# Layer-0 edge aggregation: odd edge tiles summed by a single fp32 matmul in place of the high/low float32r pair

A Trainium2 kernel in raw Bass, reviewed for correctness before it was run.

## The reference

~~~python
import numpy as np
import jax
import jax.numpy as jnp
def _softmax(x, axis=-1):
    return jax.nn.softmax(x, axis=axis)
def _gelu(x):
    return jax.nn.gelu(x, approximate=True)
def _silu(x):
    return jax.nn.silu(x)
def _sigmoid(x):
    return jax.nn.sigmoid(x)
def _layernorm(x, axis=-1, eps=1e-05):
    m = jnp.mean(x, axis=axis, keepdims=True)
    v = jnp.var(x, axis=axis, keepdims=True)
    return (x - m) / jnp.sqrt(v + eps)
def _scatter_add(tgt, idx, src, axis=0):
    return tgt.at[idx].add(src)
def _segment_sum(src, seg, n):
    return jax.ops.segment_sum(src, seg, n)
kernel_name = 'mk_gnn_resnorm_d2_gnn_r8_bdb2ae'
def setup_inputs(seed: int=0):
    np.random.seed(seed)
    _w = jnp.asarray
    def _rec_inputs():
        import jax
        import jax.numpy as jnp
        _gk = jax.random.key(seed)
        x = -0.0002117 + 1 * jax.random.normal(jax.random.fold_in(_gk, 1), (1250, 512), jnp.float32)
        _s = jax.random.randint(jax.random.fold_in(_gk, 2), (10000,), 0, 1250, jnp.int32)
        _d = jax.random.randint(jax.random.fold_in(_gk, 3), (10000,), 0, 1250, jnp.int32)
        _loop = jnp.arange(1250, dtype=jnp.int32)
        src = jnp.concatenate([_s, _d, _loop])
        dst = jnp.concatenate([_d, _s, _loop])
        _o = jnp.argsort(dst, stable=True)
        src = src[_o]
        dst = dst[_o]
        edge_attr_128 = 0.000283511 + 1.00007 * jax.random.normal(jax.random.fold_in(_gk, 11), (21250, 128), jnp.float32)
        edge_attr_64 = -5.3897e-05 + 0.999841 * jax.random.normal(jax.random.fold_in(_gk, 12), (21250, 64), jnp.float32)
        return (x, src, dst, edge_attr_128, edge_attr_64)
    x, src, dst, edge_attr_128, edge_attr_64 = _rec_inputs()
    def _L0_gnn_setup():
        import jax, jax.numpy as jnp
        import numpy as np
        N, E, H, ED = (6250, 50000, 512, 64)
        BN_EPS = 1e-05
        def _bn(h, g, b):
            mu = jnp.mean(h, axis=0)
            var = jnp.mean(jnp.square(h - mu), axis=0)
            return (h - mu) * jax.lax.rsqrt(var + BN_EPS) * g + b
        key = jax.random.key(seed)
        ks = jax.random.split(key, 8)
        s = lambda d: 1.0 / np.sqrt(d)
        return {'x': jax.random.normal(ks[0], (N, H), jnp.float32), 'edge_attr': jax.random.normal(ks[1], (E, ED), jnp.float32), 'edge_index': jax.random.randint(ks[2], (2, E), 0, N, jnp.int32), 'W_e': jax.random.normal(ks[3], (ED, H), jnp.float32) * s(ED), 'b_e': jnp.zeros((H,), jnp.float32), 'W1': jax.random.normal(ks[4], (H, 2 * H), jnp.float32) * s(H), 'b1': jnp.zeros((2 * H,), jnp.float32), 'g1': jnp.ones((2 * H,), jnp.float32), 'beta1': jnp.zeros((2 * H,), jnp.float32), 'W2': jax.random.normal(ks[5], (2 * H, H), jnp.float32) * s(2 * H), 'b2': jnp.zeros((H,), jnp.float32), 'g2': jnp.ones((H,), jnp.float32), 'beta2': jnp.zeros((H,), jnp.float32), 'eps': jnp.zeros((), jnp.float32)}
    _L0_gnn_all = _L0_gnn_setup()
    _L0_gnn_in = {k: v for k, v in _L0_gnn_all.items() if k in ('W_e', 'b_e', 'W1', 'b1', 'g1', 'beta1', 'W2', 'b2', 'g2', 'beta2', 'eps')}
    del _L0_gnn_all
    def _L1_gnn_setup():
        import jax, jax.numpy as jnp
        import numpy as np
        N, E = (1250, 18750)
        HD, ED = (512, 128)
        BN_EPS = 1e-05
        key = jax.random.key(seed)
        ks = jax.random.split(key, 16)
        s = 0.02
        return {'h': jax.random.normal(ks[0], (N, HD), jnp.float32), 'edge_index': jax.random.randint(ks[1], (2, E), 0, N, jnp.int32), 'edge_attr': jax.random.normal(ks[2], (E, ED), jnp.float32), 'W1': jax.random.normal(ks[3], (HD, HD + ED), jnp.float32) * s, 'b1': jnp.zeros((HD,), jnp.float32), 'W2': jax.random.normal(ks[4], (HD, HD), jnp.float32) * s, 'b2': jnp.zeros((HD,), jnp.float32), 'W_ih': jax.random.normal(ks[5], (3 * HD, HD), jnp.float32) * s, 'W_hh': jax.random.normal(ks[6], (3 * HD, HD), jnp.float32) * s, 'b_ih': jnp.zeros((3 * HD,), jnp.float32), 'b_hh': jnp.zeros((3 * HD,), jnp.float32), 'gamma': jnp.ones((HD,), jnp.float32), 'beta': jnp.zeros((HD,), jnp.float32), 'run_mean': jnp.zeros((HD,), jnp.float32), 'run_var': jnp.ones((HD,), jnp.float32)}
    _L1_gnn_all = _L1_gnn_setup()
    _L1_gnn_in = {k: v for k, v in _L1_gnn_all.items() if k in ('W1', 'b1', 'W2', 'b2', 'W_ih', 'W_hh', 'b_ih', 'b_hh', 'gamma', 'beta', 'run_mean', 'run_var')}
    del _L1_gnn_all
    return {'x': x, 'src': src, 'dst': dst, 'edge_attr_128': edge_attr_128, 'edge_attr_64': edge_attr_64, 'L0_gnn_W_e': _L0_gnn_in['W_e'], 'L0_gnn_b_e': _L0_gnn_in['b_e'], 'L0_gnn_W1': _L0_gnn_in['W1'], 'L0_gnn_b1': _L0_gnn_in['b1'], 'L0_gnn_g1': _L0_gnn_in['g1'], 'L0_gnn_beta1': _L0_gnn_in['beta1'], 'L0_gnn_W2': _L0_gnn_in['W2'], 'L0_gnn_b2': _L0_gnn_in['b2'], 'L0_gnn_g2': _L0_gnn_in['g2'], 'L0_gnn_beta2': _L0_gnn_in['beta2'], 'L0_gnn_eps': _L0_gnn_in['eps'], 'L1_gnn_W1': _L1_gnn_in['W1'], 'L1_gnn_b1': _L1_gnn_in['b1'], 'L1_gnn_W2': _L1_gnn_in['W2'], 'L1_gnn_b2': _L1_gnn_in['b2'], 'L1_gnn_W_ih': _L1_gnn_in['W_ih'], 'L1_gnn_W_hh': _L1_gnn_in['W_hh'], 'L1_gnn_b_ih': _L1_gnn_in['b_ih'], 'L1_gnn_b_hh': _L1_gnn_in['b_hh'], 'L1_gnn_gamma': _L1_gnn_in['gamma'], 'L1_gnn_beta': _L1_gnn_in['beta'], 'L1_gnn_run_mean': _L1_gnn_in['run_mean'], 'L1_gnn_run_var': _L1_gnn_in['run_var']}
def reference(x, src, dst, edge_attr_128, edge_attr_64, L0_gnn_W_e, L0_gnn_b_e, L0_gnn_W1, L0_gnn_b1, L0_gnn_g1, L0_gnn_beta1, L0_gnn_W2, L0_gnn_b2, L0_gnn_g2, L0_gnn_beta2, L0_gnn_eps, L1_gnn_W1, L1_gnn_b1, L1_gnn_W2, L1_gnn_b2, L1_gnn_W_ih, L1_gnn_W_hh, L1_gnn_b_ih, L1_gnn_b_hh, L1_gnn_gamma, L1_gnn_beta, L1_gnn_run_mean, L1_gnn_run_var):
    import jax
    import jax.numpy as jnp
    def _L0_gnn_ref(x, edge_attr, edge_index, W_e, b_e, W1, b1, g1, beta1, W2, b2, g2, beta2, eps):
        import jax, jax.numpy as jnp
        import numpy as np
        N, E, H, ED = (6250, 50000, 512, 64)
        BN_EPS = 1e-05
        def _bn(h, g, b):
            mu = jnp.mean(h, axis=0)
            var = jnp.mean(jnp.square(h - mu), axis=0)
            return (h - mu) * jax.lax.rsqrt(var + BN_EPS) * g + b
        src, dst = (edge_index[0], edge_index[1])
        msg = jax.nn.relu(x[src] + edge_attr @ W_e + b_e)
        aggr = jax.ops.segment_sum(msg, dst, num_segments=x.shape[0])
        h = (1.0 + eps) * x + aggr
        h = jax.nn.silu(_bn(h @ W1 + b1, g1, beta1))
        h = h @ W2 + b2
        return jax.nn.silu(_bn(h, g2, beta2))
    def _L1_gnn_ref(h, edge_index, edge_attr, W1, b1, W2, b2, W_ih, W_hh, b_ih, b_hh, gamma, beta, run_mean, run_var):
        import jax, jax.numpy as jnp
        import numpy as np
        N, E = (1250, 18750)
        HD, ED = (512, 128)
        BN_EPS = 1e-05
        src, dst = (edge_index[0], edge_index[1])
        m_in = jnp.concatenate([h[src], edge_attr], axis=1)
        m = jax.nn.relu(m_in @ W1.T + b1) @ W2.T + b2
        agg = jax.ops.segment_sum(m, dst, num_segments=h.shape[0])
        gi = agg @ W_ih.T + b_ih
        gh = h @ W_hh.T + b_hh
        i_r, i_z, i_n = jnp.split(gi, 3, axis=1)
        h_r, h_z, h_n = jnp.split(gh, 3, axis=1)
        r = jax.nn.sigmoid(i_r + h_r)
        z = jax.nn.sigmoid(i_z + h_z)
        n = jnp.tanh(i_n + r * h_n)
        h_new = (1.0 - z) * n + z * h
        bn = gamma * (h_new - run_mean) * jax.lax.rsqrt(run_var + BN_EPS) + beta
        return h + bn
    edge_index = jnp.stack([src, dst])
    x = _layernorm(x + _L0_gnn_ref(x, edge_attr_64, edge_index, L0_gnn_W_e, L0_gnn_b_e, L0_gnn_W1, L0_gnn_b1, L0_gnn_g1, L0_gnn_beta1, L0_gnn_W2, L0_gnn_b2, L0_gnn_g2, L0_gnn_beta2, L0_gnn_eps), axis=-1)
    x = _layernorm(x + _L1_gnn_ref(x, edge_index, edge_attr_128, L1_gnn_W1, L1_gnn_b1, L1_gnn_W2, L1_gnn_b2, L1_gnn_W_ih, L1_gnn_W_hh, L1_gnn_b_ih, L1_gnn_b_hh, L1_gnn_gamma, L1_gnn_beta, L1_gnn_run_mean, L1_gnn_run_var), axis=-1)
    return x
_drawn_inputs = setup_inputs
def setup_inputs(seed=0):
    import zlib
    import numpy as np
    out = dict(_drawn_inputs(seed))
    spreads = {'L0_gnn_b_e': (0.0, 0.1),
     'L0_gnn_b1': (0.0, 0.8),
     'L0_gnn_g1': (1.0, 0.2),
     'L0_gnn_beta1': (0.0, 0.1),
     'L0_gnn_b2': (0.0, 0.8),
     'L0_gnn_g2': (1.0, 0.2),
     'L0_gnn_beta2': (0.0, 0.1),
     'L1_gnn_b1': (0.0, 0.1),
     'L1_gnn_b2': (0.0, 0.1),
     'L1_gnn_b_ih': (0.0, 0.456),
     'L1_gnn_b_hh': (0.0, 0.613),
     'L1_gnn_gamma': (1.0, 0.2),
     'L1_gnn_beta': (0.0, 0.1),
     'L1_gnn_run_mean': (0.0, 0.1),
     'L1_gnn_run_var': (1.0, 0.575)}
    factors = {}
    for name, (base, spread) in spreads.items():
        noise = np.random.default_rng([zlib.crc32(name.encode()), seed]).standard_normal(out[name].shape)
        drawn = base * np.exp(spread * noise) if base else spread * noise
        out[name] = jnp.asarray(drawn.astype(out[name].dtype))
    for name, factor in factors.items():
        out[name] = (out[name] * factor).astype(out[name].dtype)
    return out
~~~

## The kernel before

This version passed the check below.

Parts that the change does not touch are left out, as marked.

~~~python
from contextlib import ExitStack
import concourse.bass as bass
from concourse import mybir
F32 = mybir.dt.float32
F32R = mybir.dt.float32r
I32 = mybir.dt.int32
ALU = mybir.AluOpType
ACT = mybir.ActivationFunctionType
P = 128
N, E, D = 1250, 21250, 512
ED0, ED1 = 64, 128
H0 = 2 * D
EPS = 1e-5
KD = D // P
KH = H0 // P
GROUP = 12
JOIN = 1
TILES = -(-E // P)
GROUPS = -(-TILES // GROUP)
CHUNK = 4
CHUNKS = -(-TILES // CHUNK)
UNITS = -(-TILES // JOIN)
BLOCKS = -(-N // P)
RAW, EDGE_BANKS, MSG, HOT, RING = 8, 4, 4, 3, 3
LOW_LAG, SUM_LAG = 2 // JOIN, 4 // JOIN
FROM_X = 12
COPY_AFTER, TURN_AFTER, ADD_AFTER = 0, 1, 2
XB = 2
XQ = BLOCKS // XB
NODE_CHUNKS = [(0, 4 * P), (4 * P, 3 * P), (7 * P, N - 7 * P)]
COLS = {}
# ... lines 32 to 35 left out
NCOLS = sum(w for _, w in COLS.values())
KB = 1024
def rows_in(block):
    return min(P, N - block * P)
def blocks_of(q):
    at, w = NODE_CHUNKS[q]
    return range(at // P, -(-(at + w) // P))
def gnn_program(nc, x, src, dst, attr0, attr1, W_e, b_e, W1, W2, V1h, V1e, v_b1, V2, v_b2, Wg, cols, out):
    with ExitStack() as ctx:
# ... lines 45 to 47 left out
        def at(name, shape, dt, offset):
            return nc.alloc_sbuf_tensor_at(name, shape, dt, offset=offset)
        def sem(name):
            return ctx.enter_context(nc.semaphore(name))
        def psum(name, shape):
            return ctx.enter_context(nc.psum_tensor(name, shape, F32))
        small = [base]
        def keep(name, width, dt=F32, parts=P):
            t = at(name, [parts, width], dt, small[0])
            small[0] += -(-width * 4 // 64) * 64
            assert small[0] <= A0, name
            return t
        src_sb = keep("src_sb", TILES, I32)
        dst_i = keep("dst_i", TILES, I32)
# ... lines 62 to 84 left out
        def vec(name, k=0):
            return col[:, COLS[name][0] + k:COLS[name][0] + k + 1]
        W1_hi = at("W1_hi", [P, KD, H0], F32R, A0)
        W1_lo = at("W1_lo", [P, KD, H0], F32R, A0 + 16 * KB)
        W2_hi = at("W2_hi", [P, KH, D], F32R, A0 + 32 * KB)
        W2_lo = at("W2_lo", [P, KH, D], F32R, A0 + 48 * KB)
        W1_raw = at("W1_raw", [P, KD, H0], F32, A0 + 16 * KB)
        W2_raw = at("W2_raw", [P, KH, D], F32, A0 + 48 * KB)
        x_in = at("x_in", [P, BLOCKS, D], F32, A0 + 32 * KB)
        xb = at("xb", [P, BLOCKS, D], F32, B0 + 104 * KB)
        be_bc = at("be_bc", [P, D], F32, B0 + 124 * KB)
        iota_i = at("iota_i", [P, P], I32, B0 + 126 * KB)
        be_raw = at("be_raw", [1, D], F32, B0 + 127 * KB)
        be_hi = at("be_hi", [1, D], F32R, B0 + 129 * KB)
        be_lo = at("be_lo", [1, D], F32R, B0 + 131 * KB)
        agg = [at("agg0", [P, KD, N], F32, B0 + 20 * KB), at("agg1", [P, KD, N], F32, B0 + 20 * KB)]
        raw = [at("raw0", [P, RAW, D], F32, B0), at("raw1", [P, RAW, D], F32, B0 + 80 * KB)]
        attr = [at("attr0_sb", [P, RING, CHUNK * P], F32, B0 + 42 * KB),
                at("attr1_sb", [P, RING, CHUNK * P], F32, A0 + 20 * KB)]
        attr_hl = at("attr_hl", [P, RING, CHUNK * P], F32R, B0 + 48 * KB)
        attr_hi = at("attr_hi", [P, RING, CHUNK * P], F32R, B0)
        attr_lo = at("attr_lo", [P, RING, CHUNK * P], F32R, B0 + 6 * KB)
        E0, E1 = B0 + 68 * KB, A0 + 40 * KB
        msg_hi = [at("msg_hi0", [P, MSG, D], F32R, E0), at("msg_hi1", [P, MSG, D], F32R, E1)]
        msg_lo = [at("msg_lo0", [P, MSG, D], F32R, E0 + 8 * KB), at("msg_lo1", [P, MSG, D], F32R, E1 + 8 * KB)]
        hot = [at("hot0", [P, HOT, CHUNK, P], F32R, B0 + 84 * KB), at("hot1", [P, HOT, CHUNK, P], F32R, A0 + 34 * KB)]
        sums = [at("sums0", [P, 2, D], F32, B0 + 54 * KB), at("sums1", [P, 2, D], F32, E1 + 16 * KB)]
        lf_msg = [at("lf_msg0", [P, D], F32, B0 + 60 * KB), at("lf_msg1", [P, D], F32, A0 + 62 * KB)]
        lf_hot = [at("lf_hot0", [P, P], F32, B0 + 18 * KB), at("lf_hot1", [P, P], F32, A0 + 61 * KB)]
        We_raw = at("We_raw", [P, D], F32, B0 + 62 * KB)
        We_hi = at("We_hi", [P, D], F32R, B0 + 64 * KB)
        We_lo = at("We_lo", [P, D], F32R, B0 + 66 * KB)
        V1e_sb = at("V1e_sb", [P, D], F32, A0 + 28 * KB)
        V1e_hi = at("V1e_hi", [P, D], F32R, A0 + 30 * KB)
        V1e_lo = at("V1e_lo", [P, D], F32R, A0 + 32 * KB)
        h_hi = at("h_hi", [P, KD, N], F32R, B0)
        h_lo = at("h_lo", [P, KD, N], F32R, B0 + 20 * KB)
        s_hi = at("s_hi", [P, KH, N], F32R, B0 + 40 * KB)
        s_lo = at("s_lo", [P, KH, N], F32R, B0 + 80 * KB)
        pre = at("pre", [P, 2, N], F32, B0 + 120 * KB)
        y_t = at("y_t", [P, KD, N], F32, B0)
        rows = at("rows", [P, BLOCKS, D], F32, A0)
        V1h_raw = at("V1h_raw", [P, KD, D], F32, A0 + 20 * KB)
        V1h_hi = at("V1h_hi", [P, KD, D], F32R, B0 + 20 * KB)
        V1h_lo = at("V1h_lo", [P, KD, D], F32R, B0 + 28 * KB)
        x1_hi = at("x1_hi", [P, KD, N], F32R, B0 + 40 * KB)
        x1_lo = at("x1_lo", [P, KD, N], F32R, B0 + 60 * KB)
        table_sb = at("table_sb", [P, 2, D], F32, A0 + 52 * KB)
# ... lines 133 to 156 left out
        xb_dram = nc.dram_tensor("xb_dram", [BLOCKS * P, D], F32).ap()
        table_dram = nc.dram_tensor("table_dram", [N, D], F32).ap()
# ... lines 159 to 192 left out
        gate_bias_ready = sem("gate_bias_ready")
        dve_step = sem("dve_step")
        (add_mm, added, relued, low, hot_ready, summed, window_copied, window_turned, window_added,
         attr_high, attr_split) = ([sem(f"{n}{L}") for L in range(2)] for n in (
             "add_mm", "added", "relued", "low", "hot_ready", "summed", "window_copied", "window_turned",
             "window_added", "attr_high", "attr_split"))
        gathered = [[sem(f"gathered{L}_{i}") for i in range(RAW)] for L in range(2)]
        attr_in = [[sem(f"attr_in{L}_{i}") for i in range(RING)] for L in range(2)]
        lf_free, lf_idx_ready, lf_gathered, lf_attr_in, lf_mm, lf_msg_steps, lf_hot_ready, lf_summed, lf_copied, lf_turned, lf_added = (
            [sem(f"{n}{L}") for L in range(2)] for n in (
                "lf_free", "lf_idx_ready", "lf_gathered", "lf_attr_in", "lf_mm", "lf_msg_steps", "lf_hot_ready",
                "lf_summed", "lf_copied", "lf_turned", "lf_added"))
        attr_dram, attr_parts = [attr0, attr1], [ED0, ED1]
        left_value = any_left[0:1, 0:1]
        def wait(engine, semaphore, value):
            if not isinstance(value, int) or value > 0:
                engine.wait_ge(semaphore, value)
        def wait_gathered(engine, L, t):
            engine.wait_ge(gathered[L][t % RAW], (t // RAW + 1) * 16)
        def unit_tiles(u):
            return range(u * JOIN, min(TILES, (u + 1) * JOIN))
        def last_unit(g):
            return (min(TILES, (g + 1) * GROUP) - 1) // JOIN
        def chunk_tiles(c):
            return range(c * CHUNK, min(TILES, (c + 1) * CHUNK))
        def chunks_in(units):
            return min(CHUNKS, -(-units * JOIN // CHUNK))
        def product_done(c):
            return chunk_tiles(c).stop // JOIN if chunk_tiles(c).stop % JOIN == 0 else UNITS
        def feature_major(b):
            return b[:, :].rearrange("p (k n) -> p k n", k=KD)
        block = ctx.enter_context(nc.Block())
        @block.sync
        def _(sp):
            def load_chunk(L, c):
                rows_of = attr_parts[L]
                wait(sp, attr_split[L], c - RING + 1)
                for h in range(P // rows_of):
                    sp.dma_start(attr[L][h * rows_of:(h + 1) * rows_of, c % RING, :],
                                 attr_dram[L][:, c * CHUNK * P:(c + 1) * CHUNK * P]
                                 ).then_inc(attr_in[L][c % RING], 16)
            def load_leftover_attr(L):
                sp.wait_ge(flag_ready, 1)
# ... lines 236 to 288 left out
            for m in range(KD):
                if m:
                    sp.wait_ge(wg_split, m)
                part = slice(0, (1 if m == 0 else 2) * KD * 3 * P)
                sp.dma_start(Wg_raw[:, part], Wg[m][:, part]).then_inc(wg_in, 16)
            for b in range(BLOCKS):
                sp.wait_ge(fin_ready, b + 1)
                sp.dma_start(out[b * P:b * P + rows_in(b), :], fin[0:rows_in(b), b % 2, :]).then_inc(fin_out[b % 2], 16)
            for i in range(2):
                sp.wait_ge(fin_out[i], 16 * (BLOCKS // 2))
        @block.gpsimd
        def _(pool):
            def in_register(name, value):
                pool.reg_mov(counts[name], pool.to_reg(value))
                return counts[name]
            counts = {name: pool.alloc_register(f"count_{name}") for name in ("one", "other")}
            def wait_table(L):
                if L == 0:
                    pool.wait_ge(xb_out, 16 * XQ)
                else:
                    for i in range(2):
                        pool.wait_ge(table_out[i], 16 * (BLOCKS // 2))
            def gather(L, t):
                table = tables[L]
                if L == 0 and t < FROM_X:
                    table = x
                else:
                    wait_table(L)
                wait(pool, low[L], -(-(t - RAW + 1) // JOIN))
                pool.indirect_dma_start(raw[L][:, t % RAW, :], None, table,
                                        bass.IndirectOffsetOnAxis(ap=src_sb[:, t:t + 1], axis=0)
                                        ).then_inc(gathered[L][t % RAW], 16)
            def gather_leftover(L):
                pool.wait_ge(flag_ready, 1)
                left = pool.value_load(left_value, min_val=0, max_val=1)
                with pool.If(left > 0):
                    with pool.Fori(0, TILES) as t:
                        pool.wait_ge(lf_free[L], t + 1)
                        nc.gpsimd.tensor_copy(lf_idx[:, :], src_sb[:, bass.ds(t, 1)]).then_inc(lf_idx_ready[L], 1)
                        copied = in_register("one", t + 1)
                        wait_table(L)
                        pool.wait_ge(lf_idx_ready[L], copied)
                        pool.indirect_dma_start(raw[L][:, 0, :], None, tables[L],
                                                bass.IndirectOffsetOnAxis(ap=lf_idx[:, :], axis=0)
                                                ).then_inc(lf_gathered[L], 16)
            def rstd(n, slot):
                pool.wait_ge(var_ready, n)
                nc.gpsimd.tensor_tensor(moments[:, slot * 4 + 2:slot * 4 + 3], moments[:, slot * 4 + 1:slot * 4 + 2],
                                        minus_half[:, 0:1], ALU.pow).then_inc(rstd_ready, 1)
            nc.gpsimd.iota(iota_i[:, :], [[1, P]], base=0, channel_multiplier=0).then_inc(pool_consts, 1)
            nc.gpsimd.memset(minus_half[:, :], -0.5).then_inc(pool_consts, 1)
            nc.gpsimd.memset(ones[:, :], 1.0).then_inc(pool_consts, 1)
            nc.gpsimd.memset(ident[:, :], 0.0).then_inc(pool_consts, 1)
            pool.wait_ge(pool_consts, 4)
            nc.gpsimd.affine_select(out=ident[:, :], in_=ident[:, :], compare_op=ALU.not_equal, fill=1.0, base=0,
                                    pattern=[[-1, P]], channel_multiplier=1).then_inc(pool_consts, 1)
            pool.wait_ge(src_in, 16)
            n = 0
            for L in range(2):
                for t in range(TILES):
                    gather(L, t)
                    if L == 1 and t == RAW - 1:
                        pool.wait_ge(table_mm, BLOCKS)
                        pool.wait_ge(vb2_split, 1)
                        for k in range(KD):
                            nc.gpsimd.memset(agg[1][:, k, :], 0.0).then_inc(agg_zero, 1)
                        nc.gpsimd.memset(deg_r[:, :].bitcast(F32), 0.0).then_inc(agg_zero, 1)
                gather_leftover(L)
                if L == 0:
                    for c in range(KH + KD):
                        n += 1
                        rstd(n, c % 2)
                else:
                    n += 1
                    pool.wait_ge(var_ready, n)
                    nc.gpsimd.tensor_tensor(bn_scale[:, :], bn_scale[:, :], minus_half[:, :],
                                            ALU.pow).then_inc(rstd_ready, 1)
                for b in range(BLOCKS):
                    n += 1
                    rstd(n, b % 2)
        @block.tensor
        def _(pe):
            def product(acc, terms, start=True, stop=True):
                passes = [(a, b) for a_hi, a_lo, b_hi, b_lo in terms for a, b in ((a_hi, b_hi), (a_hi, b_lo), (a_lo, b_hi))]
                for i, (a, b) in enumerate(passes):
                    mm = nc.tensor.matmul(acc, a, b, start=start and i == 0,
                                          stop=stop and i == len(passes) - 1)
                return mm
            def edge_product(L, u):
                wait(pe, added[L], u - EDGE_BANKS // JOIN + 1)
                for t in unit_tiles(u):
                    c, ks = t // CHUNK, slice(t % CHUNK * P, (t % CHUNK + 1) * P)
                    if t % CHUNK == 0:
                        pe.wait_ge(attr_split[L], c + 1)
                    acc = bank[t % EDGE_BANKS]
                    if L == 0:
                        passes = [(attr_hl[:, c % RING, ks], We_hi[:, :]), (attr_hl[:, c % RING, ks], We_lo[:, :])]
                    else:
                        hi, lo = attr_hi[:, c % RING, ks], attr_lo[:, c % RING, ks]
                        passes = [(hi, V1e_hi[:, :]), (hi, V1e_lo[:, :]), (lo, V1e_hi[:, :])]
                    if L == 0 and t < FROM_X:
                        if t == 0:
                            pe.wait_ge(be_split, 1)
                        passes += [(ones_row[:, :], be_hi[:, :]), (ones_row[:, :], be_lo[:, :])]
                    for n, (features, W) in enumerate(passes):
                        mm = nc.tensor.matmul(acc, features, W, start=n == 0, stop=n == len(passes) - 1)
                mm.then_inc(add_mm[L], 1)
            def sum_product(L, u):
                pe.wait_ge(low[L], u + 1)
                for t in unit_tiles(u):
                    g, c = t // GROUP, t // CHUNK
                    start, stop = t % GROUP == 0, t % GROUP == GROUP - 1 or t == TILES - 1
                    if t % CHUNK == 0:
                        pe.wait_ge(hot_ready[L], c + 1)
                    if start:
                        wait(pe, window_copied[L], g - 1)
                    acc, h = sum_bank[g % 2], hot[L][:, c % HOT, t % CHUNK, :]
                    nc.tensor.matmul(acc, h, msg_hi[L][:, t % MSG, :], start=start, stop=False)
                    mm = nc.tensor.matmul(acc, h, msg_lo[L][:, t % MSG, :], start=False, stop=stop)
                    if L == 1 and t == chunk_tiles(c).stop - 1:
                        mm = degrees(c)
                mm.then_inc(summed[L], 1)
            def degrees(c):
                tiles = chunk_tiles(c)
                g = tiles.start // GROUP
                if tiles.start % GROUP == 0:
                    wait(pe, degree_added, g)
                for t in tiles:
                    stop = t % GROUP == GROUP - 1 or t == TILES - 1
                    mm = nc.tensor.matmul(degree_bank[0:2, 0:P], ones_r[:, :], hot[1][:, c % HOT, t % CHUNK, :],
                                          start=t % GROUP == 0, stop=stop)
                return mm
            def turn_window(L, g):
                pe.wait_ge(window_copied[L], g + 1)
                wait(pe, window_added[L], g)
                if L == 0 and g == 0:
                    pe.wait_ge(agg_start, BLOCKS)
                for k in range(KD):
                    tr = nc.tensor.transpose(turn_bank[:, k * P:(k + 1) * P], sums[L][:, g % 2, k * P:(k + 1) * P],
                                             ident[:, :])
                tr.then_inc(window_turned[L], 1)
            def turn_x(b):
                pe.wait_ge(x_in_done[b // XB], 16)
                if b == 0:
                    pe.wait_ge(pool_consts, 5)
                else:
                    pe.wait_ge(agg_start, b)
                for k in range(KD):
                    tr = nc.tensor.transpose(turn_bank[:, k * P:(k + 1) * P], x_in[:, b, k * P:(k + 1) * P], ident[:, :])
                tr.then_inc(x_turned, 1)
            def edges(L):
                for u in range(UNITS + SUM_LAG + TURN_AFTER):
                    if u < UNITS:
                        edge_product(L, u)
                    if L == 0:
                        for b in range(u * JOIN, min(BLOCKS, (u + 1) * JOIN)):
                            turn_x(b)
                    if L == 0 and u == 12:
                        pe.wait_ge(left_ready, 1)
                        nc.tensor.matmul(misc[0:1, 16:17], left_n[:, 0:1], ones[:, 0:1], start=True,
                                         stop=True).then_inc(left_counted, 1)
                    if 0 <= u - SUM_LAG < UNITS:
                        sum_product(L, u - SUM_LAG)
                    for g in range(GROUPS):
                        if last_unit(g) + SUM_LAG + TURN_AFTER == u:
                            turn_window(L, g)
            def leftover(L):
                pe.wait_ge(flag_ready, 1)
                left = pe.value_load(left_value, min_val=0, max_val=1)
                with pe.If(left > 0):
                    K, W = attr_parts[L], (We_raw, V1e_sb)[L]
                    with pe.Fori(0, TILES) as t:
                        pe.wait_ge(lf_attr_in[L], t * 16 + 16)
                        pe.wait_ge(lf_free[L], t + 1)
                        nc.tensor.matmul(lf_bank[:, :], attr[L][0:K, 0, 0:P], W[0:K, :], start=True,
                                         stop=True).then_inc(lf_mm[L], 1)
                        for b in range(BLOCKS):
                            pe.wait_ge(lf_hot_ready[L], t * BLOCKS + b + 1)
                            mm = nc.tensor.matmul(sum_bank[0][:, :], lf_hot[L][:, :], lf_msg[L][:, :], start=True, stop=True)
                            if L == 1:
                                mm = nc.tensor.matmul(degree_bank[0:2, 0:P], ones[:, 0:2], lf_hot[L][:, :], start=True, stop=True)
                            mm.then_inc(lf_summed[L], 1)
                            pe.wait_ge(lf_copied[L], t * BLOCKS + b + 1)
                            for k in range(KD):
                                tr = nc.tensor.transpose(turn_bank[:, k * P:(k + 1) * P], sums[L][:, 0, k * P:(k + 1) * P],
                                                         ident[:, :])
                            tr.then_inc(lf_turned[L], 1)
                    pe.wait_ge(agg_done[L], 1)
            def first_product(L, q, acc, terms, start):
                pe.wait_ge(agg_low[L], blocks_of(q).stop)
                for k, term in enumerate(terms):
# ... lines 480 to 489 left out
            for W_hi, W_lo, X_hi, X_lo, K, M in ((W1_hi, W1_lo, h_hi, h_lo, KD, KH), (W2_hi, W2_lo, s_hi, s_lo, KH, KD)):
# ... lines 491 to 502 left out
                for i, (m, q) in enumerate(each):
# ... lines 504 to 508 left out
                    if K == KD and m == 0:
                        first_product(0, q, acc, terms(m, q, range(K)), True).then_inc(mlp_mm, 1)
                    elif i < early:
                        product(acc, terms(m, q, [K - 2, K - 1]), start=False).then_inc(mlp_mm, 1)
                    else:
                        product(acc, terms(m, q, range(K))).then_inc(mlp_mm, 1)
                    n += 1
            pe.wait_ge(mlp_out, 3 * (KH + KD))
# ... lines 517 to 552 left out
            def gate(m, q, source, g):
                X_hi, X_lo = ((m_hi, m_lo), (x1_hi, x1_lo))[source]
                a, w = NODE_CHUNKS[q]
                return [(Wg_hi[m % 2][:, source, k, g, :], Wg_lo[m % 2][:, source, k, g, :],
                         X_hi[:, k, a:a + w], X_lo[:, k, a:a + w]) for k in range(KD)]
            pe.wait_ge(added[1], UNITS)
            pe.wait_ge(wh_split, 1)
            w = NODE_CHUNKS[0][1]
# ... lines 561 to 564 left out
            for m in range(KD):
                ms = slice(m * P, (m + 1) * P)
                pe.wait_ge(v2_split, m + 1)
                for q, (a, w) in enumerate(NODE_CHUNKS):
                    if m == 0:
                        pe.wait_ge(vb2_split, 1)
                    if n >= 3:
                        pe.wait_ge(m_low, n - 2)
                    acc = bank[4 + n % 3][:, 0:w]
                    nc.tensor.matmul(acc, v_b2_hl[:, ms], deg_r[:, a:a + w], start=True, stop=False)
                    terms = [(V2_hi[:, k, ms], V2_lo[:, k, ms], r_hi[:, k, a:a + w], r_lo[:, k, a:a + w]) for k in range(KD)]
                    mm = first_product(1, q, acc, terms, False) if m == 0 else product(acc, terms, start=False)
                    mm.then_inc(m_mm, 1)
                    n += 1
            def turn_back(blocks):
                for b in blocks:
# ... lines 581 to 583 left out
                    for k in range(KD):
                        tr = nc.tensor.transpose(last_bank[b][0:r, k * P:(k + 1) * P], bn_t[:, k, b * P:b * P + r], ident[:, :])
                    tr.then_inc(fin_turned, 1)
            n = 0
            for m in range(KD):
                pe.wait_ge(wg_split, m + 1)
                for a, w in NODE_CHUNKS:
# ... lines 591 to 603 left out
                    if n:
                        product(four[0][:, 0:w], gate(m, q, 1, 0), stop=False)
                    if m == 0:
                        pe.wait_ge(m_low, 3 * (KD - 1) + q + 1)
                    product(four[0][:, 0:w], gate(m, q, 0, 0), start=False).then_inc(gate_mm, 1)
                    if n >= 3 * KD - 2:
                        pe.wait_ge(gru_done, n)
# ... lines 611 to 618 left out
                    if n:
                        product(four[3][:, 0:w], gate(m, q, 1, 1), stop=False)
                    product(four[3][:, 0:w], gate(m, q, 0, 1), start=False).then_inc(gate_mm, 1)
                    n += 1
            pe.wait_ge(gru_done, n)
            turn_back(blocks_of(2))
        @block.scalar
        def _(act):
            def copy(to, of):
                return nc.scalar.activation(to, of, ACT.Copy)
            def copy_window(L, g):
                act.wait_ge(summed[L], last_unit(g) + 1)
                if g >= 2:
                    act.wait_ge(window_turned[L], g - 1)
                copy(sums[L][:, g % 2, :], sum_bank[g % 2]).then_inc(window_copied[L], 1)
            def high_features(L, c):
                act.wait_ge(attr_in[L][c % RING], (c // RING + 1) * (32, 16)[L])
                if c >= RING:
                    act.wait_ge(add_mm[L], product_done(c - RING))
                copy((attr_hl, attr_hi)[L][:, c % RING, :], attr[L][:, c % RING, :]).then_inc(attr_high[L], 1)
            def message_high(L, u):
                tiles = unit_tiles(u)
                act.wait_ge(added[L], u + 1)
                wait(act, summed[L], u - MSG // JOIN + 1)
                a, b = tiles.start % MSG, tiles.start % RAW
                nc.scalar.activation(msg_hi[L][:, a:a + len(tiles), :], raw[L][:, b:b + len(tiles), :],
                                     ACT.Relu).then_inc(relued[L], 1)
            def start_sums(b):
                r = rows_in(b)
                act.wait_ge(x_turned, b + 1)
                if b == 0:
                    act.wait_ge(eps_ready, 1)
                nc.scalar.activation(agg[0][:, :, b * P:b * P + r], feature_major(turn_bank)[:, :, 0:r], ACT.Identity,
                                     scale=one_eps[:, 0:1]).then_inc(agg_start, 1)
            def edges(L):
                for c in range(2):
                    high_features(L, c)
                chunk = 2
                for u in range(UNITS + SUM_LAG + COPY_AFTER):
                    while chunk < min(CHUNKS, chunks_in(u + 1) + 1):
                        high_features(L, chunk)
                        chunk += 1
                    if L == 0:
                        for b in range(u * JOIN, min(BLOCKS, (u + 1) * JOIN)):
                            start_sums(b)
                    if u < UNITS:
                        message_high(L, u)
                    for g in range(GROUPS):
# ... lines 667 to 675 left out
            def silu(c):
                act.wait_ge(bn_ready, c + 1)
                to = pre[:, c % 2, :] if c < KH else y_t[:, c - KH, :]
                at4 = 4 * (c % 2)
                for a, w in NODE_CHUNKS if c == KH + KD - 1 else [(0, N)]:
                    nc.scalar.activation(to[:, a:a + w], pre[:, c % 2, a:a + w], ACT.Silu, scale=moments[:, at4 + 2:at4 + 3],
                                         bias=moments[:, at4 + 3:at4 + 4]).then_inc(silu_done, 1)
            n = 0
            for c in range(KH + KD):
                if c == KH:
                    silu(c - 1)
                for q, (a, w) in enumerate(NODE_CHUNKS):
                    act.wait_ge(mlp_mm, n + 1)
                    if c >= 2 and q == 0:
                        act.wait_ge(s_split, min(c - 1, KH))
                        act.wait_ge(silu_done, c - 1)
                    nc.scalar.activation(pre[:, c % 2, a:a + w], bank[2 + n % 6][:, 0:w], ACT.Identity,
                                         bias=vec("b1", c) if c < KH else vec("b2", c - KH)).then_inc(mlp_out, 1)
                    n += 1
                    if q == 0 and c not in (0, KH):
                        silu(c - 1)
            silu(KH + KD - 1)
# ... lines 698 to 741 left out
        def _(dve):
            steps = [0]
            def link(ins):
                steps[0] += 1
                ins.then_inc(dve_step, 1)
                dve.wait_ge(dve_step, steps[0])
            def low_part(to, value, high):
                return nc.vector.tensor_tensor(to, value, high.bitcast(F32), ALU.subtract)
            def split(hi, lo, raw):
                link(nc.vector.tensor_copy(hi, raw))
                return low_part(lo, raw, hi)
# ... lines 753 to 782 left out
            def low_features(L, c):
                dve.wait_ge(attr_high[L], c + 1)
                s = c % RING
                if L == 0:
                    i = low_part(attr_hl[ED0:P, s, :], attr[0][ED0:P, s, :], attr_hl[ED0:P, s, :])
                else:
                    i = low_part(attr_lo[:, s, :], attr[1][:, s, :], attr_hi[:, s, :])
                i.then_inc(attr_split[L], 1)
            def one_hots(L, c):
                if c >= HOT:
                    dve.wait_ge(summed[L], product_done(c - HOT))
                tiles = chunk_tiles(c)
                nodes = iota_f[:, :].unsqueeze(1).broadcast_to([P, len(tiles), P])
                own = in_window[:, tiles.start:tiles.stop].unsqueeze(2).broadcast_to([P, len(tiles), P])
                nc.vector.tensor_tensor(hot[L][:, c % HOT, 0:len(tiles), :], nodes, own, ALU.is_equal).then_inc(hot_ready[L], 1)
            def low_messages(L, u):
                tiles = unit_tiles(u)
                dve.wait_ge(relued[L], u + 1)
                a, b = tiles.start % MSG, tiles.start % RAW
                nc.vector.scalar_tensor_tensor(msg_lo[L][:, a:a + len(tiles), :], raw[L][:, b:b + len(tiles), :], 0.0,
                                               msg_hi[L][:, a:a + len(tiles), :].bitcast(F32), ALU.max,
                                               ALU.subtract).then_inc(low[L], 1)
            def add_products(L, u):
                tiles = unit_tiles(u)
                for t in tiles:
                    wait_gathered(dve, L, t)
                dve.wait_ge(add_mm[L], u + 1)
                a, b = tiles.start % EDGE_BANKS, tiles.start % RAW
                rows = raw[L][:, b:b + len(tiles), :]
                nc.vector.tensor_tensor(rows, banks[:, a:a + len(tiles), :], rows, ALU.add).then_inc(added[L], 1)
            def add_window(L, g):
                first_node = dve.value_load(base_i[0:1, g:g + 1], min_val=0, max_val=N - P)
                if g == 0 and L == 0:
                    dve.wait_ge(agg_start, BLOCKS)
                elif g == 0:
                    dve.wait_ge(agg_zero, KD + 1)
                dve.wait_ge(window_turned[L], g + 1)
# ... lines 820 to 838 left out
                split(W1_hi[:, :, ms], W1_lo[:, :, ms], W1_raw[:, :, ms]).then_inc(w1_split, 1)
            def split_w2(k):
                split(W2_hi[:, k, :], W2_lo[:, k, :], W2_raw[:, k, :]).then_inc(w2_split, 1)
            def split_v2(m):
                ms = slice(m * P, (m + 1) * P)
                split(V2_hi[:, :, ms], V2_lo[:, :, ms], V2_raw[:, :, ms]).then_inc(v2_split, 1)
            def edges(L):
                for c in range(2):
                    low_features(L, c)
                one_hots(L, 0)
                chunk, hots = 2, 1
                for u in range(UNITS + SUM_LAG + ADD_AFTER):
                    if u < UNITS:
                        add_products(L, u)
                    if L == 0 and u == 8:
                        count_left()
                    if L == 0 and u == 16:
                        left_flag()
                    if L == 0 and u * JOIN < XQ:
                        for q in range(u * JOIN, min(XQ, (u + 1) * JOIN)):
                            make_xb(q)
                    if 0 <= u - LOW_LAG < UNITS:
                        low_messages(L, u - LOW_LAG)
                    while chunk < min(CHUNKS, chunks_in(u + 1) + 1):
                        low_features(L, chunk)
                        chunk += 1
                    while hots < min(CHUNKS, chunks_in(u + 1)):
                        one_hots(L, hots)
                        hots += 1
                    for g in range(GROUPS):
                        if last_unit(g) + SUM_LAG + ADD_AFTER == u:
                            add_window(L, g)
                    if L == 0 and u == UNITS + SUM_LAG:
                        dve.wait_ge(w1_in, 16)
                        for m in range(W1_FIRST):
                            split_w1(m)
                leftover(L)
            def leftover(L):
                dve.wait_ge(flag_ready, 1)
                left = dve.value_load(left_value, min_val=0, max_val=1)
                with dve.If(left > 0):
                    dve.wait_ge(window_added[L], GROUPS)
                    if L == 1:
                        dve.wait_ge(degree_added, GROUPS)
                    nc.vector.nop().then_inc(lf_free[L], 1)
                    with dve.Fori(0, TILES) as t:
                        dve.wait_ge(lf_gathered[L], t * 16 + 16)
                        dve.wait_ge(lf_mm[L], t + 1)
                        nc.vector.tensor_copy(lf_dst[:, :], dst_left[:, bass.ds(t, 1)]).then_inc(lf_msg_steps[L], 1)
                        nc.vector.tensor_tensor(lf_msg[L][:, :], lf_bank[:, :], raw[L][:, 0, :],
                                                ALU.add).then_inc(lf_msg_steps[L], 1)
                        dve.wait_ge(lf_msg_steps[L], t * 3 + 2)
# ... lines 891 to 919 left out
            def add_stats(slot, parts, q, value):
                at = slot * 18 + q * 6
                return nc.vector.bn_stats(stats[0:parts, at:at + 6], value)
            def variance(slot, parts, n):
                link(nc.vector.bn_aggr(moments[0:parts, slot * 4:slot * 4 + 2], stats[0:parts, slot * 18:slot * 18 + 6 * n]))
# ... lines 925 to 940 left out
            for c in range(KH + KD):
# ... lines 942 to 965 left out
                if c == KH:
                    dve.wait_ge(v1h_in, 16)
                    split(V1h_hi[:, :, :], V1h_lo[:, :, :], V1h_raw[:, :, :]).then_inc(v1h_split, 1)
            def normalize(to, parts, slot):
                rstd_now()
                return nc.vector.tensor_scalar(to, lnx[0:parts, slot, :], moments[0:parts, slot * 4:slot * 4 + 1],
# ... lines 972 to 1084 left out
def kernel(**inputs):
# ... lines 1086 to 1088 left out
    a = {k: np.asarray(v) for k, v in inputs.items()}
    def by_tile(index, fill, tiles=TILES):
        full = np.full(tiles * P, fill, index.dtype)
        full[:E] = index
# ... lines 1093 to 1124 left out
    args = [nc.dram_tensor(k, v.shape, mybir.dt.from_np(v.dtype), kind="ExternalInput").ap() for k, v in arrays.items()]
    args.append(nc.dram_tensor("out", (N, D), F32, kind="ExternalOutput").ap())
# ... lines 1127 to 1130 left out
~~~

## The change

In layer 0 the Vector engine makes a low part of every message tile so that two float32r matmuls can sum it at nearly fp32 precision. This version takes that work off the Vector engine for odd tiles. The Scalar engine writes the whole fp32 ReLU result into the same message slot through the view `msg_whole`, and TensorE sums it with one fp32 matmul against the one-hot seen through `hot_whole`. Even tiles and all of layer 1 keep the split, and the waits on `low` are recounted so that odd tiles wait on `relued` instead.

~~~diff
--- before.py
+++ after.py
@@ -107,8 +107,10 @@
         E0, E1 = B0 + 68 * KB, A0 + 40 * KB
         msg_hi = [at("msg_hi0", [P, MSG, D], F32R, E0), at("msg_hi1", [P, MSG, D], F32R, E1)]
         msg_lo = [at("msg_lo0", [P, MSG, D], F32R, E0 + 8 * KB), at("msg_lo1", [P, MSG, D], F32R, E1 + 8 * KB)]
         hot = [at("hot0", [P, HOT, CHUNK, P], F32R, B0 + 84 * KB), at("hot1", [P, HOT, CHUNK, P], F32R, A0 + 34 * KB)]
+        msg_whole = at("msg_whole", [P, MSG, D], F32, E0)
+        hot_whole = at("hot_whole", [P, HOT, CHUNK, P], F32, B0 + 84 * KB)
         sums = [at("sums0", [P, 2, D], F32, B0 + 54 * KB), at("sums1", [P, 2, D], F32, E1 + 16 * KB)]
         lf_msg = [at("lf_msg0", [P, D], F32, B0 + 60 * KB), at("lf_msg1", [P, D], F32, A0 + 62 * KB)]
         lf_hot = [at("lf_hot0", [P, P], F32, B0 + 18 * KB), at("lf_hot1", [P, P], F32, A0 + 61 * KB)]
         We_raw = at("We_raw", [P, D], F32, B0 + 62 * KB)
@@ -210,8 +212,12 @@
         def wait_gathered(engine, L, t):
             engine.wait_ge(gathered[L][t % RAW], (t // RAW + 1) * 16)
         def unit_tiles(u):
             return range(u * JOIN, min(TILES, (u + 1) * JOIN))
+        def whole(L, t):
+            return L == 0 and t % 2 == 1
+        def lows(L, t):
+            return (t + 1) // 2 if L == 0 else t
         def last_unit(g):
             return (min(TILES, (g + 1) * GROUP) - 1) // JOIN
         def chunk_tiles(c):
             return range(c * CHUNK, min(TILES, (c + 1) * CHUNK))
@@ -313,9 +319,12 @@
                 if L == 0 and t < FROM_X:
                     table = x
                 else:
                     wait_table(L)
-                wait(pool, low[L], -(-(t - RAW + 1) // JOIN))
+                if t >= RAW and whole(L, t - RAW):
+                    pool.wait_ge(relued[L], t - RAW + 1)
+                elif t >= RAW:
+                    pool.wait_ge(low[L], lows(L, t - RAW + 1))
                 pool.indirect_dma_start(raw[L][:, t % RAW, :], None, table,
                                         bass.IndirectOffsetOnAxis(ap=src_sb[:, t:t + 1], axis=0)
                                         ).then_inc(gathered[L][t % RAW], 16)
             def gather_leftover(L):
@@ -393,19 +402,26 @@
                     for n, (features, W) in enumerate(passes):
                         mm = nc.tensor.matmul(acc, features, W, start=n == 0, stop=n == len(passes) - 1)
                 mm.then_inc(add_mm[L], 1)
             def sum_product(L, u):
-                pe.wait_ge(low[L], u + 1)
                 for t in unit_tiles(u):
+                    if whole(L, t):
+                        pe.wait_ge(relued[L], t + 1)
+                    else:
+                        pe.wait_ge(low[L], lows(L, t + 1))
                     g, c = t // GROUP, t // CHUNK
                     start, stop = t % GROUP == 0, t % GROUP == GROUP - 1 or t == TILES - 1
                     if t % CHUNK == 0:
                         pe.wait_ge(hot_ready[L], c + 1)
                     if start:
                         wait(pe, window_copied[L], g - 1)
                     acc, h = sum_bank[g % 2], hot[L][:, c % HOT, t % CHUNK, :]
-                    nc.tensor.matmul(acc, h, msg_hi[L][:, t % MSG, :], start=start, stop=False)
-                    mm = nc.tensor.matmul(acc, h, msg_lo[L][:, t % MSG, :], start=False, stop=stop)
+                    if whole(L, t):
+                        mm = nc.tensor.matmul(acc, hot_whole[:, c % HOT, t % CHUNK, :], msg_whole[:, t % MSG, :], start=start,
+                                              stop=stop)
+                    else:
+                        nc.tensor.matmul(acc, h, msg_hi[L][:, t % MSG, :], start=start, stop=False)
+                        mm = nc.tensor.matmul(acc, h, msg_lo[L][:, t % MSG, :], start=False, stop=stop)
                     if L == 1 and t == chunk_tiles(c).stop - 1:
                         mm = degrees(c)
                 mm.then_inc(summed[L], 1)
             def degrees(c):
@@ -640,9 +656,10 @@
                 tiles = unit_tiles(u)
                 act.wait_ge(added[L], u + 1)
                 wait(act, summed[L], u - MSG // JOIN + 1)
                 a, b = tiles.start % MSG, tiles.start % RAW
-                nc.scalar.activation(msg_hi[L][:, a:a + len(tiles), :], raw[L][:, b:b + len(tiles), :],
+                to = msg_whole if whole(L, u) else msg_hi[L]
+                nc.scalar.activation(to[:, a:a + len(tiles), :], raw[L][:, b:b + len(tiles), :],
                                      ACT.Relu).then_inc(relued[L], 1)
             def start_sums(b):
                 r = rows_in(b)
                 act.wait_ge(x_turned, b + 1)
@@ -856,9 +873,9 @@
                         left_flag()
                     if L == 0 and u * JOIN < XQ:
                         for q in range(u * JOIN, min(XQ, (u + 1) * JOIN)):
                             make_xb(q)
-                    if 0 <= u - LOW_LAG < UNITS:
+                    if 0 <= u - LOW_LAG < UNITS and not whole(L, u - LOW_LAG):
                         low_messages(L, u - LOW_LAG)
                     while chunk < min(CHUNKS, chunks_in(u + 1) + 1):
                         low_features(L, chunk)
                         chunk += 1
~~~

## The check

The check is the build for the chip, then a run in the instruction-level simulator with its race detector on. The run must end, and the outputs must be finite and agree with the reference within bounds. The ways it can end:

A. it passes
B. a data race: two accesses to the same memory (SBUF, PSUM or DRAM) that nothing orders, a PSUM bank conflict among them
C. a semaphore race: a wait that different increments can meet, or an increment or clear that is not ordered with a wait and can change what the wait sees
D. deadlock or hang: instructions wait on each other for ever, whether the build finds the cycle, the simulator stops, or the run times out
E. NaN or inf turns up in an output or on the way
F. wrong values: finite, but they differ from the reference by more than the check allows
G. a read of memory that was never written or still holds another tile's data, or an access out of bounds
H. the build refuses the kernel: no space, an operand or instruction that the hardware rules do not allow, or a check of the builder such as low-precision accumulation
I. the chip stops the program with an error

## The review, before the run

Constants: `TILES` = 167, `JOIN` = 1, so a unit is a tile. `RAW` = 8, `MSG` = 4, `GROUP` = 12, `CHUNK` = 4. Both ring depths are even, so a slot always holds tiles of one parity.

**Counts on `low[0]`.** The Vector engine now increments it only for even tiles, 84 times (t = 0, 2, …, 166). For an even tile TensorE waits for `lows(0, t + 1)` = t/2 + 1, which is exactly the ordinal of that tile's increment. For an even slot the gather waits for `lows(0, t - 7)` = (t-8)/2 + 1, also exact. In layer 1 `lows` returns t, which gives the old thresholds. No visible wait asks `low[0]` for more than 84. A wait for `UNITS` in the lines left out would hang, but none is shown.

**`raw0` reuse.** For an odd slot the last reader is now the ReLU on the Scalar engine. The gather waits `relued[L], t - RAW + 1`. That ReLU itself waited on `added`, so the Vector engine's read and write of the slot is covered, and so is the earlier gather that the add waited for. For an even slot `low` follows both `relued` and the low pass. The first eight gathers of each layer skip the wait, as before.

**Message slots.** ACT still waits `summed[L], u - MSG + 1` before writing slot u % 4. The single fp32 matmul carries that increment, because `mm` is assigned on both branches. The reader waits `relued >= t + 1`. Even-tile writes to `msg_lo` come after `relued`, hence after `summed` for u-4. The odd slots of `msg_lo0` are now never written, and nothing shown reads them.

**One-hots.** `hot_whole` has the offset, shape and 6 KB size of `hot0`. The wait on `hot_ready` at `t % CHUNK == 0` precedes the odd tiles of that chunk. Reuse of the slot waits for `summed`, which counts both kinds of tile. `hot_whole` has no writer under its own name, but its bytes were written through `hot[0]`, so the read does not meet fresh NaN.

**PSUM groups.** A group starts at a multiple of 12, always an even tile, so `start=True` stays on a float32r matmul. Tile 12g+11 is odd, and its one matmul carries `stop`. The last tile, 166, is even and stops on the low matmul. The Trainium skill's page on PSUM says that a matmul without the first flag accumulates where the bits are set, so fp32 added after float32r in one bank is sound. The bank handover through `window_copied` is unchanged.

**Progress.** TensorE waits for less on odd tiles. `low_messages` for even u still waits for `relued >= u + 1`, which ACT supplies without needing the removed passes. No new cycle appears.

**End of phase.** Tile 166 is even, so the last `summed` still implies every `low` and every `relued`. Memory reused later (`h_hi` over `raw0`, `s_hi` over the message slots) keeps its ordering through the final windows.

**Build rules.** Both operands of the new matmul are F32. The leftover path already builds an F32 matmul of the same shape, `lf_hot` by `lf_msg` into `sum_bank[0]`. Overlapping views of different dtype already exist (`W1_raw` over `W1_lo`). `msg_whole` is written only at odd slots and the float32r reads touch even slots, so no float32r operand sees unrounded data.

**Numerics.** The one-hot is exactly 0 or 1 and the message stays whole in fp32, so the sum is at least as accurate as the split.

The place that deserves the least trust is the split of waits between `low[0]` and `relued[0]`, because any use of `low[0]` outside the visible lines would still assume 167 increments. Second is the F32 view of one-hots produced as float32r.

Chances: A 88%, B 3%, C 1%, D 3%, E 0.5%, F 1%, G 1%, H 2%, I 0.5%.

Forecast: A

## The result

The version read memory that it had not written, or went out of bounds.

~~~text
RuntimeError: Attempt to read data for sbuf tensor hot_whole_103 (id: 60) accessed memory that's potentially conflicting with
  - hot0_100 (line 49, 
~~~

## The repair

A later version passed the same check. Against the failing version:

~~~diff
--- before.py
+++ after.py
@@ -103,19 +103,18 @@
                 at("attr1_sb", [P, RING, CHUNK * P], F32, A0 + 20 * KB)]
         attr_hl = at("attr_hl", [P, RING, CHUNK * P], F32R, B0 + 48 * KB)
         attr_hi = at("attr_hi", [P, RING, CHUNK * P], F32R, B0)
         attr_lo = at("attr_lo", [P, RING, CHUNK * P], F32R, B0 + 6 * KB)
         E0, E1 = B0 + 68 * KB, A0 + 40 * KB
         msg_hi = [at("msg_hi0", [P, MSG, D], F32R, E0), at("msg_hi1", [P, MSG, D], F32R, E1)]
         msg_lo = [at("msg_lo0", [P, MSG, D], F32R, E0 + 8 * KB), at("msg_lo1", [P, MSG, D], F32R, E1 + 8 * KB)]
         hot = [at("hot0", [P, HOT, CHUNK, P], F32R, B0 + 84 * KB), at("hot1", [P, HOT, CHUNK, P], F32R, A0 + 34 * KB)]
         msg_whole = at("msg_whole", [P, MSG, D], F32, E0)
-        hot_whole = at("hot_whole", [P, HOT, CHUNK, P], F32, B0 + 84 * KB)
         sums = [at("sums0", [P, 2, D], F32, B0 + 54 * KB), at("sums1", [P, 2, D], F32, E1 + 16 * KB)]
         lf_msg = [at("lf_msg0", [P, D], F32, B0 + 60 * KB), at("lf_msg1", [P, D], F32, A0 + 62 * KB)]
         lf_hot = [at("lf_hot0", [P, P], F32, B0 + 18 * KB), at("lf_hot1", [P, P], F32, A0 + 61 * KB)]
         We_raw = at("We_raw", [P, D], F32, B0 + 62 * KB)
         We_hi = at("We_hi", [P, D], F32R, B0 + 64 * KB)
         We_lo = at("We_lo", [P, D], F32R, B0 + 66 * KB)
         V1e_sb = at("V1e_sb", [P, D], F32, A0 + 28 * KB)
         V1e_hi = at("V1e_hi", [P, D], F32R, A0 + 30 * KB)
         V1e_lo = at("V1e_lo", [P, D], F32R, A0 + 32 * KB)
@@ -410,19 +409,19 @@
                         pe.wait_ge(low[L], lows(L, t + 1))
                     g, c = t // GROUP, t // CHUNK
                     start, stop = t % GROUP == 0, t % GROUP == GROUP - 1 or t == TILES - 1
                     if t % CHUNK == 0:
                         pe.wait_ge(hot_ready[L], c + 1)
                     if start:
                         wait(pe, window_copied[L], g - 1)
                     acc, h = sum_bank[g % 2], hot[L][:, c % HOT, t % CHUNK, :]
                     if whole(L, t):
-                        mm = nc.tensor.matmul(acc, hot_whole[:, c % HOT, t % CHUNK, :], msg_whole[:, t % MSG, :], start=start,
+                        mm = nc.tensor.matmul(acc, h.bitcast(F32), msg_whole[:, t % MSG, :], start=start,
                                               stop=stop)
                     else:
                         nc.tensor.matmul(acc, h, msg_hi[L][:, t % MSG, :], start=start, stop=False)
                         mm = nc.tensor.matmul(acc, h, msg_lo[L][:, t % MSG, :], start=False, stop=stop)
                     if L == 1 and t == chunk_tiles(c).stop - 1:
                         mm = degrees(c)
                 mm.then_inc(summed[L], 1)
             def degrees(c):
                 tiles = chunk_tiles(c)
~~~

## Which parts matter

Each of these was run through the same check:

- only the part of the repair at lines 419 to 419 (from `mm = nc.tensor.matmul(acc, hot_whole[:, c % HOT, t % CHUNK, :], msg_wh`) of the failing version: passed the check

## Why

The fault is the allocation of the one-hot view together with the read that uses it. The line `hot_whole = at("hot_whole", [P, HOT, CHUNK, P], F32, B0 + 84 * KB)` makes a second SBUF tensor on the bytes of `hot0`. It is not a view of `hot0`: it comes from its own `alloc_sbuf_tensor_at` call and has its own name and id, as the message's `hot_whole_103 (id: 60)` shows.

The only visible writer of the layer-0 one-hots is the Vector engine in `one_hots`. It writes `hot[L][:, c % HOT, 0:len(tiles), :]`, which for layer 0 is the tensor `hot0`. Nothing writes `hot_whole`.

In `sum_product`, tile 0 is even and reads `h`, a slice of `hot[0]`, after `pe.wait_ge(hot_ready[L], c + 1)`. Tile 1 is the first odd tile, so in code order it is the first for which `whole(L, t)` is true. Its matmul takes `hot_whole[:, c % HOT, t % CHUNK, :]` as the stationary operand, with c = 0 and index 1.

Those bytes were last written under `hot0`. The simulator refuses a read like this matmul's, through one tensor, of bytes that still belong to another. The message says so: a read for `hot_whole_103` is potentially conflicting with `hot0_100`. The message does not name the tile.

`msg_whole` is also a second tensor, placed over `msg_hi0`, but it does not fail in the same way. ACT writes odd slots through `msg_whole` and TensorE reads odd slots through `msg_whole`. Even slots are written and read through `msg_hi[0]`. `MSG` is 4, so a slot never changes parity, and each byte is read under the name that wrote it. The repaired version keeps `msg_whole` and passes.

The part of the repair that matters is the matmul line: `h.bitcast(F32)` replaces `hot_whole[...]`. `h` is the slice of `hot[0]` that the Vector engine wrote, and `bitcast` changes the dtype without leaving that tensor. The run of this line alone passed the check. Deleting the `hot_whole` allocation is therefore tidying: an overlapping tensor that nothing reads or writes does no harm here.

The repair changes no address, no wait and no operand value. It charges the read to the tensor that was written. This is more than silencing, because the simulator now follows that read under the tensor its writer used, and the whole check passes with it. The printed code shows no wrong data that the repair had to correct.

The tool text is cut off after `hot0_100 (line 49, `. Whether it listed further tensors, and which instruction it named, is not settled by what is shown.

## On a chip

Probably no harm on a chip: only the checker objects. This rests on the code: `hot_whole` has the same offset, shape and element size as `hot0`, TensorE waits on `hot_ready` before the read, and the repaired version reads the same bytes as F32 and gets the right values in the simulator; no chip run is shown.

## The review in hindsight

The review reached the exact place and closed it with the wrong rule: "`hot_whole` has no writer under its own name, but its bytes were written through `hot[0]`, so the read does not meet fresh NaN." That answers only the rule for memory never written. The simulator also refuses such a matmul's read of bytes that still belong to another tensor, and the first half of the sentence states that very condition.

The precedent it cited for the build rules, "Overlapping views of different dtype already exist (`W1_raw` over `W1_lo`)", holds for the build but does not carry over to the read. The visible split, `split(W1_hi[:, :, ms], W1_lo[:, :, ms], W1_raw[:, :, ms])`, reads `W1_raw` and writes `W1_lo`. It does not read under one name what was written under the other. Building with overlapping tensors is a different question from reading across them.

The code also showed the accepted idiom. `low_part` uses `high.bitcast(F32)`, and `low_messages` uses `msg_hi[L][...].bitcast(F32)`, to read a float32r tensor as F32. A new F32 tensor read where the others use `bitcast` was the visible warning.

The review ranked the F32 view of the one-hots second for least trust, yet gave G 1%. Its semaphore counts were not contradicted: the one-line repair passes with the same waits.

## What to carry to other kernels

When a change adds a second tensor on bytes already in use, list for each byte the name that last wrote it and the name that reads it. A read under a name that did not write the bytes can be refused by the simulator, as here, even where semaphores order it. To read the same data with another dtype, take a `bitcast` of the tensor that was written. If a separate overlapping tensor is kept, check that writer and reader of each byte both use it, as with `msg_whole`, and that waits still order every reuse of the shared bytes.
